# A change to a kernel

A Trainium2 kernel in raw Bass for eight cores. Each change is traced through the code before it is run; then its result is given, and at the end why.

## The inputs

From the reference program:

~~~python
kernel_name = 'mk_seq_postln_d1_jaxref_1024_78b8cc'
def setup_inputs(seed: int = 0):
    np.random.seed(seed)
    _w = jnp.asarray
    def _L0_attn_setup():
        import jax, jax.numpy as jnp
        import numpy as np
        from math import sqrt
        D_MODEL = 1024
        NUM_HEADS = 16
        MASK_VAL = -100000000.0
        def _proj_heads(x, w, h):
            d = w.shape[0] // h
            w = w.reshape(h, d, w.shape[1])
            return jnp.einsum('bsi,hdi->bhsd', x, w)
        key = jax.random.key(seed)
        k1, k2, k3, k4, k5 = jax.random.split(key, 5)
        scale = 1.0 / sqrt(D_MODEL)
        return {'in_features': jax.random.normal(k1, (2, 2048, D_MODEL), dtype=jnp.float32), 'q_proj_weight': jax.random.normal(k2, (D_MODEL, D_MODEL), dtype=jnp.float32) * scale, 'k_proj_weight': jax.random.normal(k3, (D_MODEL, D_MODEL), dtype=jnp.float32) * scale, 'v_proj_weight': jax.random.normal(k4, (D_MODEL, D_MODEL), dtype=jnp.float32) * scale, 'o_proj_weight': jax.random.normal(k5, (D_MODEL, D_MODEL), dtype=jnp.float32) * scale}
    _L0_attn_in = _L0_attn_setup()
    def _L0_ffn_setup():
        import jax, jax.numpy as jnp
        import numpy as np
        DIM = 1024
        def _reference_tuple_inner(x, W_r, W_k, W_v, mu_r, mu_k):
            B, T, C = x.shape
            x_prev = jnp.concatenate([jnp.zeros((B, 1, C), x.dtype), x[:, :-1, :]], axis=1)
            xr = mu_r * x + (1.0 - mu_r) * x_prev
            xk = mu_k * x + (1.0 - mu_k) * x_prev
            r = jax.nn.sigmoid(jnp.einsum('btc,dc->btd', xr, W_r))
            k = jnp.einsum('btc,dc->btd', xk, W_k)
            k_act = jnp.square(jax.nn.relu(k))
            out = r * jnp.einsum('btc,dc->btd', k_act, W_v)
            new_state = x[:, -1, :]
            return (out, new_state)
        key = jax.random.key(seed)
        ks = jax.random.split(key, 6)
        B, T, C = (8, 2048, DIM)
        x = jax.random.normal(ks[0], (B, T, C), dtype=jnp.float32)
        s = 1.0 / np.sqrt(C)
        W_r = jax.random.uniform(ks[1], (C, C), jnp.float32, -s, s)
        W_k = jax.random.uniform(ks[2], (C, C), jnp.float32, -s, s)
        W_v = jax.random.uniform(ks[3], (C, C), jnp.float32, -s, s)
        mu_r = jax.random.uniform(ks[4], (C,), jnp.float32)
        mu_k = jax.random.uniform(ks[5], (C,), jnp.float32)
        return {'x': x, 'W_r': W_r, 'W_k': W_k, 'W_v': W_v, 'mu_r': mu_r, 'mu_k': mu_k}
    _L0_ffn_in = _L0_ffn_setup()
    _d = {
        "L0_attn_in_features": _L0_attn_in["in_features"],
        "L0_attn_q_proj_weight": _L0_attn_in["q_proj_weight"],
        "L0_attn_k_proj_weight": _L0_attn_in["k_proj_weight"],
        "L0_attn_v_proj_weight": _L0_attn_in["v_proj_weight"],
        "L0_attn_o_proj_weight": _L0_attn_in["o_proj_weight"],
        "L0_ffn_W_r": _L0_ffn_in["W_r"],
        "L0_ffn_W_k": _L0_ffn_in["W_k"],
        "L0_ffn_W_v": _L0_ffn_in["W_v"],
        "L0_ffn_mu_r": _L0_ffn_in["mu_r"],
        "L0_ffn_mu_k": _L0_ffn_in["mu_k"],
    }
    _x0 = _d["L0_attn_in_features"]
    _d["L0_attn_in_features"] = jax.random.normal(jax.random.fold_in(jax.random.key(seed), 1), (16, 2048, 1024), dtype=_x0.dtype)
    del _x0
    return _d
~~~

## The kernel

This version passes the check below. Parts that the changes do not touch are left out, as marked.

~~~python
import numpy as np
import ml_dtypes
from contextlib import ExitStack
import concourse.bass as bass
import concourse.mybir as mybir
from concourse.bass_utils import run_bass_kernel_spmd
F32 = mybir.dt.float32
BF16 = mybir.dt.bfloat16
I32 = mybir.dt.int32
AF = mybir.ActivationFunctionType
ALU = mybir.AluOpType
SEQS = 2
T = 2048
D = 1024
NCH = 8
SPW = 512
NSP = T // SPW
G = SEQS * NSP
# ... lines 19 to 25 left out
NR = 3
# ... lines 27 to 29 left out
XALT = (1,)
DENSE = 1.75
HALF = DENSE / 2
AGE = 3.0
class Ctr:
    def __init__(self, ctx, nc, name):
        self.h = ctx.enter_context(nc.semaphore(name))
        self.v = 0
    def inc(self, instr, by, when):
        instr.then_inc(self.h, by)
        self.v += by
        return (self, self.v, when)
class Lane:
# ... lines 43 to 47 left out
    def need(self, *toks):
        for t in toks:
            if t is None:
                continue
            c, v, when = t
            self.clock = max(self.clock, when)
            if self.seen.get(c, 0) < v:
                self.e.wait_ge(c.h, v)
                self.seen[c] = v
    def done(self, instr, us=0.0):
        self.clock += us
        return self.c.inc(instr, 1, self.clock + 0.1)
    def dma(self, ctr, instr, us):
        self.clock += 0.6
        return ctr.inc(instr, 16, self.clock + us)
def build_nc():
    nc = bass.Bass("TRN2", target_bir_lowering=False)
    x_h = nc.dram_tensor("x", [SEQS, T, D], F32, kind="ExternalInput").ap()
    xt_h = nc.dram_tensor("xt", [G, 128, NCH * SPW], F32, kind="ExternalInput").ap()
    w_h = {n: nc.dram_tensor(n, [2, 128, NCH * 512], F32, kind="ExternalInput").ap()
# ... lines 68 to 76 stand in the diff
        def sb(name, shape, dt):
            return ctx.enter_context(nc.sbuf_tensor(name, shape, dt))
        def ps(name, cols):
            return ctx.enter_context(nc.psum_tensor(name, [128, cols], F32))
        PE = Lane(nc.tensor, Ctr(ctx, nc, "s_pe"))
        VE = Lane(nc.vector, Ctr(ctx, nc, "s_ve"))
        SE = Lane(nc.scalar, Ctr(ctx, nc, "s_se"))
        GP = Lane(nc.gpsimd, Ctr(ctx, nc, "s_gp"))
        SY = Lane(nc.sync, None)
        ring = [sb(f"ring{i}", [128, NCH * 512], BF16) for i in range(RING)]
        Kt = sb("Kt", [128, NPAIR * T], BF16)
        Vt = sb("Vt", [128, 16 * D], BF16)
        xT_f = sb("xT", [128, NCH * SPW // 2], F32)
        xT_s = xT_f[:].bitcast(BF16)
# ... lines 91 to 106 stand in the diff
        idf = sb("idf_s", [128, 128], F32)
        tri = sb("tri_s", [128, 128], BF16)
        ones = sb("ones", [128, 32], BF16)
        murs = sb("murs", [128, 8], F32)
        muks = sb("muks", [128, 8], F32)
        ln = {key: {n: sb(f"{n}_{key}", [128, w], F32) for n, w in
                    [("stats", 48), ("mv", 8), ("v", 4), ("h", 4), ("y", 4), ("t", 4)]} for key in "ab"}
        S = [ps(f"S{i}", 1024) for i in range(2)]
        PVb = ps("PVb", 512)
# ... lines 116 to 121 stand in the diff
        wlc = [Ctr(ctx, nc, f"wc{i}") for i in range(RING)]
        wlk = Ctr(ctx, nc, "wk")
        wst = [Ctr(ctx, nc, f"ws{i}") for i in range(RING + 2)]
        xsl = [Ctr(ctx, nc, f"xl{i}") for i in range(8)]
        dgs = [Ctr(ctx, nc, f"dg{i}") for i in range(NB)]
        ysem = [Ctr(ctx, nc, f"ys{i}") for i in range(4)]
        tok = {}
        bg = []
        def later(lane, us, fn, *needs, first=False):
            piece = (lane, us, max([0.0] + [t[2] for t in needs if t]), fn, first)
            at = sum(p[4] for p in bg) if first else len(bg)
            bg.insert(at, piece)
        def have(key):
            while key not in tok:
                bg.pop(0)[3]()
            return tok[key]
        def fill(until):
            i = 0
            while i < len(bg):
                lane, us, at, fn, first = bg[i]
                if first or at < until - AGE:
                    us = 0.0
                if max(lane.clock, at) + us <= until + 0.3:
                    bg.pop(i)
                    fn()
                    i = 0
                else:
                    i += 1
        x1l = Vt[:, 0:2 * 520 * NCH].bitcast(F32)
        tml = Kt[:, 8192:8192 + 2 * SPW * NCH].bitcast(F32)
        banks = [DB[0][:], DB[1][:]]
        bank_free = {}
        dn = [0]
        def next_bank():
            return dn[0] % len(banks)
        def dense_bank():
            b = next_bank()
            dn[0] += 1
            PE.need(bank_free.get(b))
# ... lines 161 to 185 stand in the diff
        order = [(st, 0) for st in START]
        for g in range(1, G):
            order += stages(g)
            if g + 1 < G and (g + 1) % NSP == 0:
                order += [("V0", g + 1), ("V1", g + 1)]
        order += [(st, G - 1) for st in ("O", "F", "RV")]
        uses = [w for st, _ in order for w in HALVES[st]]
# ... lines 193 to 251 left out
        def evict(t, dst, src, *frees, relu=False):
            ve = max([VE.clock, t[2]] + [f[2] for f in frees if f]) + 0.74
            se = max([SE.clock, t[2]] + [f[2] for f in frees if f]) + 0.62
            if ve <= se:
                VE.need(t, *frees)
                return VE.done(nc.vector.tensor_scalar(out=dst, in0=src, scalar1=0.0, scalar2=None,
                                                       op0=ALU.max) if relu else
                               nc.vector.tensor_copy(out=dst, in_=src), 0.74)
            SE.need(t, *frees)
            return SE.done(nc.scalar.activation(out=dst, in_=src, func=AF.Relu) if relu else
                           nc.scalar.copy(out=dst, in_=src), 0.62)
        SY.dma(cst, nc.sync.dma_start(out=idf[:], in_=idf_h), 2.0)
        SY.dma(cst, nc.sync.dma_start(out=tri[:], in_=tri_h), 2.0)
# ... lines 265 to 270 stand in the diff
                    cast_at[0] = max(cast_at[0], GP.clock) + 2.0
                    c = slice(1024 * q, 1024 * q + 1024)
                    tok[("xt", g)] = t = GP.dma(xtq[q], GP.e.dma_start(
                        out=xT[g][:, c], in_=xt_h[g][:, c]), cast_at[0] - GP.clock)
                    tok[("xtq", g, 2 * q)] = tok[("xtq", g, 2 * q + 1)] = t
            elif g < G:
                if g in XALT:
                    GP.need(tok[("vfmm", g - 3)] if g > 3 else None)
# ... lines 279 to 286 left out
        def xtile(g, u):
            if g < G - 1:
                return x1[u][:]
            return (xT_f if u < 2 else QO_f[g % 2 ^ 1])[:, D * (u % 2):D * (u % 2) + D]
        def load_x(g, u):
            s, t0 = x_rows(g, u)
# ... lines 293 to 311 left out
        def dense_mm(b, lhs, rhs, cch):
            w = 128 // groups[0]
            for r in range(0, 128, w):
                mi = nc.tensor.matmul(out=b[r:r + w], lhsT=lhs[:, r:r + w], rhs=rhs,
                                      start=(cch == 0), stop=(cch == NCH - 1))
            return mi
        def qk_item(which, g, dch, wn, rel=True):
            c = g % NSP
            def run():
                b = dense_bank()
                if wn < len(START):
                    PE.need(tok[("wq", wn, dch % 4)])
                else:
                    PE.need(have(("w", wn)))
                for cch in range(NCH):
                    if cch == NCH // 2:
                        PE.clock += HALF
                        yield
                    PE.need(tok.get(("xtq", g, cch), have(("xt", g))))
                    o = 1024 * (dch % 4) + 128 * cch
                    mi = dense_mm(banks[b], wtile(wn)[:, o:o + 128], xT[g][:, SPW * cch:SPW * cch + SPW], cch)
                t = PE.done(mi, HALF)
                xt_read(g, t)
                fill(t[2])
                if which == "Q":
                    old = tok.get(("omm", g - 2))
                    dst = QO[g % 2][:, SPW * dch:SPW * dch + SPW]
                else:
                    old = tok.get(("pair_s", g - 1, dch)) if c == 0 else None
                    dst = Kt[:, T * dch + SPW * c:T * dch + SPW * c + SPW]
                bank_free[b] = tok[(which, g, dch)] = evict(t, dst, banks[b], old)
                if dch % 4 == 3 and rel:
                    release_weight(wn, t)
            return run
        def v_item(g, half, u, wn, rel=True):
            i = 4 * (g % NSP) + u
            def run():
                b = dense_bank()
                PE.need(have(("xt", g)), have(("w", wn)) if wn >= len(START) else None)
                for cch in range(NCH):
                    if cch == NCH // 2:
                        PE.clock += HALF
                        yield
                    PE.need(tok.get(("wq", wn, cch // 2)))
                    mi = dense_mm(banks[b], xT[g][:, SPW * cch + 128 * u:SPW * cch + 128 * u + 128],
                                  wtile(wn)[:, 512 * cch:512 * cch + 512], cch)
                t = PE.done(mi, HALF)
                fill(t[2])
                bank_free[b] = tok[("V", g, half, u)] = evict(
                    t, Vt[:, D * i + 512 * half:D * i + 512 * half + 512], banks[b],
                    tok.get(("attn_mm", g - 1)) if g % NSP == 0 else None)
                xt_read(g, t)
                if u == 3 and rel:
                    release_weight(wn, t)
            return run
        def part(g, u):
            return (0, 1, 2, 3) if g < G - 1 else (0, 1) if u < 2 else (2, 3)
# ... lines 369 to 396 left out
        def ln_stats(key, g, u, half, src):
# ... lines 398 to 403 left out
            if seen.count(u) == 2:
                VE.need(t)
                tok[(key, "aggr", g)] = ta = VE.done(nc.vector.bn_aggr(
                    out=ln[key]["mv"][:, 2 * u:2 * u + 2], in_=ln[key]["stats"][:, 12 * u:12 * u + 12]), 0.25)
                if len(seen) == 2 * len(us):
                    later(VE, 3.0, lambda: ln_rstd(key, g, us), ta, first=g == G - 1)
        def ln_apply(key, g, u):
            VE.need(tok[(key, "rstd", g, part(g, u))])
            tok[(key, "x", g, u)] = t = VE.done(nc.vector.tensor_scalar(
                out=xtile(g, u), in0=xtile(g, u), scalar1=ln[key]["mv"][:, 2 * u:2 * u + 1],
# ... lines 414 to 419 stand in the diff
                    pv_unit()
                b = dense_bank()
                if g < G - 1:
                    PE.need(have(("Oall", g)))
                else:
                    PE.need(*[have(("Opair", g, tt)) for tt in range(NPAIR - 1)], tok[("Olast", u)])
                PE.need(have(("w", wn)))
                for cch in range(NCH):
                    if cch == NCH // 2:
                        PE.clock += HALF
                        yield
                    mi = dense_mm(banks[b], QO[g % 2][:, SPW * cch + 128 * u:SPW * cch + 128 * u + 128],
                                  wtile(wn)[:, 512 * cch:512 * cch + 512], cch)
                t = PE.done(mi, HALF)
                fill(t[2])
                VE.need(t, have(("x", g, u)))
                bank_free[b] = tz = VE.done(
                    nc.vector.tensor_tensor(out=xtile(g, u)[:, 512 * half:512 * half + 512],
                                            in0=banks[b], in1=xtile(g, u)[:, 512 * half:512 * half + 512],
                                            op=ALU.add), 0.75)
                later(VE, 0.7, lambda: ln_stats("a", g, u, half, tz), tz)
                if u == 3:
                    release_weight(wn, t)
                    if half == 1:
                        tok[("omm", g)] = t
                        if g == G - 2:
# ... lines 446 to 498 stand in the diff
            v = 128 * us[0]
            c0 = SPW * ch + v
            x1k = x1l[:, 520 * ch + v:520 * ch + v + n + 1]
            tmk = tml[:, SPW * ch + v:SPW * ch + v + n]
# ... lines 503 to 509 stand in the diff
                for u in us:
                    PE.need(have(("a", "x", g, u)))
                    w = 128 * (u - us[0])
                    mi = nc.tensor.transpose(out=banks[b][:, w:w + 128],
                                             in_=xtile(g, u)[:, 128 * ch:128 * ch + 128],
                                             identity=idf[:])
                t = PE.done(mi, 0.11 * len(us))
                fill(t[2])
                bank_free[b] = tc = evict(t, x1k[:, 1:n + 1], banks[b][:, 0:n], tok[("attn_mm", g)])
                def change():
                    GP.need(tc, tok[("edge", g)], tok.get(("x1l", ch)))
                    tok[("x1l", ch)] = tc
                    tt = GP.done(nc.gpsimd.tensor_tensor(
                        out=tmk, in0=x1k[:, 1:n + 1], in1=x1k[:, 0:n], op=ALU.subtract), 0.1 + n / 512)
                    later(VE, 0.1 + n / 750, lambda: mixk(tt), tt, first=True)
                def mixk(tt):
                    VE.need(tt, tok.get(("fmm", g - 1)))
                    tok[("mixed", g, us, ch)] = VE.done(nc.vector.scalar_tensor_tensor(
                        out=xk[:, c0:c0 + n], in0=tmk, scalar=muks[:, ch:ch + 1],
                        in1=x1k[:, 0:n], op0=ALU.mult, op1=ALU.add), 0.1 + n / 750)
                    later(VE, 0.1 + n / 750, mixr, first=True)
                def mixr():
                    VE.need(tok.get(("rmm", g - 1)))
                    tok[("xr", g, us, ch)] = VE.done(nc.vector.scalar_tensor_tensor(
                        out=xr[:, c0:c0 + n], in0=tmk, scalar=murs[:, ch:ch + 1],
                        in1=x1k[:, 0:n], op0=ALU.mult, op1=ALU.add), 0.1 + n / 750)
                later(GP, 0.1 + n / 512, change, tc, first=True)
                yield
            return run
        def f_item(g, kch, us, wn):
            n = 128 * len(us)
            v = 128 * us[0]
            def run():
# ... lines 543 to 550 stand in the diff
                        PE.clock += HALF * n / 512
                        yield
                    o = 1024 * (kch % 4) + 128 * cch
                    mi = dense_mm(banks[b][:, 0:n], wtile(wn)[:, o:o + 128],
                                  xk[:, SPW * cch + v:SPW * cch + v + n], cch)
# ... lines 556 to 563 stand in the diff
                if kch % 4 == 3 and us[-1] == 3:
                    release_weight(wn, t)
                    if kch == 7:
                        tok[("fmm", g)] = t
            return run
        rn = [0]
        def rv_item(g, half, u, wr_n, wv_n):
            def run_r():
                b = dense_bank()
# ... lines 573 to 580 stand in the diff
                        PE.clock += HALF
                        yield
                    mi = dense_mm(banks[b], xr[:, SPW * cch + 128 * u:SPW * cch + 128 * u + 128],
# ... lines 584 to 590 stand in the diff
                    release_weight(wr_n, t)
                    if half == 1:
                        tok[("rmm", g)] = t
            def run_v():
                b = dense_bank()
                n = tok[("rn", g, half, u)]
                for kch in range(NCH):
                    PE.need(tok[("kact", g, part(g, u), kch)])
                PE.need(have(("w", wv_n)))
                for cch in range(NCH):
                    if cch == NCH // 2:
                        PE.clock += HALF
                        yield
                    mi = dense_mm(banks[b], kact[:, SPW * cch + 128 * u:SPW * cch + 128 * u + 128],
                                  wtile(wv_n)[:, 512 * cch:512 * cch + 512], cch)
                t = PE.done(mi, HALF)
                fill(t[2])
                VE.need(t, tok[("tanh", n)])
                bank_free[b] = tg = VE.done(nc.vector.scalar_tensor_tensor(
# ... lines 610 to 616 stand in the diff
                                                       in1=xh, op0=ALU.mult, op1=ALU.add), 0.77)
                    later(VE, 0.7, lambda: ln_stats("b", g, u, half, tw), tw)
                later(VE, 0.7, resid, tg)
                if u == 3:
                    release_weight(wv_n, t)
                    if half == 1:
                        tok[("vfmm", g)] = t
                        if g + 3 in XALT:
                            later(GP, 0.5, lambda: load_xt(g + 3), t)
            return [run_r, run_v]
        def store(g, u):
            s, t0 = x_rows(g, u)
            SY.need(tok[("b", "x", g, u)])
            tok[("ystore", g, u)] = ty = SY.dma(
                ysem[u], SY.e.dma_start(out=y_h[s, t0:t0 + 128, :], in_=xtile(g, u)), 5.0)
# ... lines 632 to 636 left out
        def s_unit(g, t, js):
            unit = []
            for j in js:
                d = j - 4 * (g % NSP)
                q0 = 128 * d if d > 0 else 0
# ... lines 642 to 646 left out
                for hh in range(2):
                    r = slice(64 * hh, 64 * hh + 64)
                    mi = nc.tensor.matmul(
# ... lines 650 to 666 left out
            def mask():
                k0 = unit[0][3]
# ... lines 669 to 676 left out
        def pv_unit():
            unit = pend.pop(0)
            for (g, t, j, k, d, q0, ts) in unit:
                first, last = j == 0, j == 4 * (g % NSP) + 3
# ... lines 681 to 691 left out
            for (g, t, j, k, d, q0, ts) in unit:
                first, last = j == 0, j == 4 * (g % NSP) + 3
                PE.need(tok.get("denfree") if first else None, ready)
                p0 = 1024 * (k % NP)
                if (g, t) == (G - 1, NPAIR - 1):
                    for r in range(0, 128, 32):
                        h0 = 512 * (r // 64)
                        mi = nc.tensor.matmul(out=DEN[r:r + 32, q0:SPW], lhsT=ones[:],
# ... lines 700 to 703 left out
                for hh in range(2):
                    for m in range(2):
# ... lines 706 to 709 left out
                        mi = nc.tensor.matmul(
# ... lines 711 to 725 left out
        def last_pair(g, t, tm):
            VE.need(tm, have(("O", pn[0] - NB)))
            b = pn[0] % NB
            for u in range(4):
                c = slice(128 * u, 128 * u + 128)
                tr = VE.done(nc.vector.reciprocal(out=rb[b][:, c], in_=DEN[:, c]), 0.92)
# ... lines 732 to 756 left out
                tok[("O", n)] = to = GP.done(nc.gpsimd.tensor_tensor(
                    out=QO[g % 2][:, SPW * t:SPW * t + SPW], in0=u_s[i][:], in1=rb[b][:],
                    op=ALU.mult), 1.35)
# ... lines 760 to 763 left out
        def attn_items(g):
            out = []
            c = g % NSP
            for t in range(NPAIR):
                for j in range(0, 4 * c + 4, 2):
                    n = sum((1 if jj < 4 * c else (4 * c + 4 - jj) / 4) for jj in (j, j + 1))
                    def run(t=t, j=j):
                        unit = s_unit(g, t, (j, j + 1))
                        pend.append(unit)
                        if len(pend) > LAG:
                            pv_unit()
                    def starts(t=t, j=j):
# ... lines 776 to 779 left out
                        at = [tok[key][2] for key in [("exp", k - 2)] + own if key in tok]
# ... lines 781 to 793 left out
        def dense_items(st, g):
            wn = [take_weight() for _ in HALVES[st]]
            def at(*keys):
                def starts():
                    return max([tok[k][2] if k in tok else PE.clock + 4.0 for k in keys]
                               + [t[2] for t in [bank_free.get(next_bank())] if t])
                return starts
            if st[0] in ("Q", "K"):
                h = int(st[1])
                def free(dch):
                    ok = at(("w", wn[0]), ("xt", g))
                    def starts():
                        if st[0] == "K" and g and g % NSP == 0 and ("pv_last", g - 1, dch) not in tok:
                            return float("inf")
                        return ok()
                    return starts
                return [(DENSE, free(dch), qk_item(st[0], g, dch, wn[0]))
                        for dch in range(4 * h, 4 * h + 4)]
            if st[0] == "V":
                return [(DENSE, at(("w", wn[0]), ("xt", g)), v_item(g, int(st[1]), u, wn[0]))
                        for u in range(4)]
            if st == "O":
# ... lines 816 to 826 stand in the diff
                for u in range(4):
                    r, v = rv_item(g, h, u, wn[2 * h], wn[2 * h + 1])
                    out += [(DENSE, at(("w", wn[2 * h])), r), (DENSE, at(("w", wn[2 * h + 1])), v)]
            return out
        def last_items():
            g = G - 1
            for i in range(4):
                banks.append(S[i // 2][:, 512 * (i % 2):512 * (i % 2) + 512])
                bank_free[2 + i] = tok[("exp", bn[0] - 2 + i // 2)]
# ... lines 836 to 844 left out
            def rv(us):
# ... lines 846 to 848 left out
        def merge(att, den, halves=False):
# ... lines 850 to 854 left out
            while ia < len(att) or idn < len(den) or part_done:
                if ia == len(att):
                    turn = False
                elif not part_done and idn == len(den):
                    turn = True
                else:
                    wa = max(0.0, att[ia][1]() - PE.clock)
                    wd = 0.0 if part_done else max(0.0, den[idn][1]() - PE.clock)
                    turn = owed <= 0.0
                    if wa > wd + 0.3:
                        turn = False
                    elif wd > wa + 0.3:
                        turn = True
# ... lines 868 to 893 left out
        held = {st: take_weight() for st in START}
        def first_items(st, g):
            h = int(st[1])
            if st[0] == "V":
                return [(DENSE, at_once, v_item(g, h, u, held[st], rel=False)) for u in range(4)]
            return [(DENSE, at_once, qk_item(st[0], g, 4 * h + q, held[st], rel=g == 1)) for q in range(4)]
# ... lines 900 to 905 stand in the diff
            lists = {key: iter(dense_items(*key)) for key in stages(g)}
            merge(attn_items(g), [next(lists[key]) for key in items_of(g)], halves=g % NSP == NSP - 1)
            if g + 1 < G and (g + 1) % NSP == 0:
                while pend:
                    pv_unit()
                merge([], dense_items("V0", g + 1) + dense_items("V1", g + 1))
        while pend:
            pv_unit()
        merge([], [(DENSE, at_once, it) for it in last_items()])
        while bg:
            bg.pop(0)[3]()
        for yy in ysem:
            nc.sync.wait_ge(yy.h, yy.v)
            nc.tensor.wait_ge(yy.h, yy.v)
    return nc
_NC_CACHE = {}
def _get_nc():
    if "nc" not in _NC_CACHE:
        _NC_CACHE["nc"] = build_nc()
    return _NC_CACHE["nc"]
def _w_layout(w):
    wt = np.asarray(w, np.float32).T
# ... lines 928 to 933 left out
def kernel(L0_attn_in_features, L0_attn_q_proj_weight, L0_attn_k_proj_weight,
# ... lines 935 to 937 left out
    ws = {
# ... lines 939 to 942 left out
        "wr": _w_layout(L0_ffn_W_r),
        "wkf": _wt_layout(L0_ffn_W_k),
        "wvf": _w_layout(L0_ffn_W_v),
    }
    mur = np.ascontiguousarray(np.asarray(L0_ffn_mu_r, np.float32).reshape(8, 128).T)
    muk = np.ascontiguousarray(np.asarray(L0_ffn_mu_k, np.float32).reshape(8, 128).T)
# ... lines 949 to 954 stand in the diff
    nc = _get_nc()
    in_maps = []
    for i in range(8):
        xi = x[2 * i:2 * i + 2]
        xt = np.ascontiguousarray(
            xi.reshape(2, 4, 512, 8, 128).transpose(0, 1, 4, 3, 2).reshape(8, 128, 8 * 512))
# ... lines 961 to 967 left out
~~~

## The check

Each version is built for the chip and then run in the instruction-level simulator with its race detector on. The run must end, and the outputs must be finite and agree with the reference within bounds. A version can fail by a data race, a semaphore race, a deadlock, NaN or inf, wrong values, a read of memory that it has not written, or a refusal by the build. The simulator fills memory that was never written with NaN and refuses most reads of bytes that still belong to an earlier tile. The race detector takes semaphore waits and drains, with what follows from them, as order. Queue order serves between TensorE's matmuls and transposes, except in the row-tile case below; on another engine it does not order a compute instruction's write after an earlier compute instruction's read, whatever the distance. It also counts as data races, when nothing orders them, two engines on one PSUM bank and 32-partition quadrant, reads included; two matmuls from different row tiles of one tiling mode into one bank and quadrant; and two Pool instructions in which different Q7 cores both read or both write the same 16 partitions, the cores being counted from each operand's start partition. A wait on an engine's compute instruction covers its earlier compute instructions. Most reads of SBUF or PSUM bytes last written under another tensor's name are refused, padding included.

## Change 1, to the kernel above

~~~diff
--- before.py
+++ after.py
@@ -68,9 +68,12 @@
            for n in WNAMES}
     mur_h = nc.dram_tensor("mur", [128, 8], F32, kind="ExternalInput").ap()
     muk_h = nc.dram_tensor("muk", [128, 8], F32, kind="ExternalInput").ap()
+    murb_h = nc.dram_tensor("murb", [128, D], F32, kind="ExternalInput").ap()
+    mukb_h = nc.dram_tensor("mukb", [128, D], F32, kind="ExternalInput").ap()
     idf_h = nc.dram_tensor("idf", [128, 128], F32, kind="ExternalInput").ap()
     tri_h = nc.dram_tensor("tri", [128, 128], BF16, kind="ExternalInput").ap()
     y_h = nc.dram_tensor("y", [SEQS, T, D], F32, kind="ExternalOutput").ap()
+    lrow = nc.dram_tensor("lrow", [1, D], F32, kind="Internal").ap()
     wscr = nc.dram_tensor("wscr", [14, 128, NCH * 512], BF16, kind="Internal").ap()
     ctx = ExitStack()
     with ctx:
@@ -91,16 +94,22 @@
         QO_f = [sb(f"QO{i}", [128, NPAIR * SPW // 2], F32) for i in range(2)]
         QO = [q[:].bitcast(BF16) for q in QO_f]
         P = sb("P", [128, NP * 1024], BF16)
-        kact = sb("kact", [128, NCH * SPW], BF16)
-        xT = [kact[:] if g in XALT else xT_s for g in range(G)]
+        kact_f = sb("kact", [128, NCH * SPW // 2], F32)
+        kact = kact_f[:].bitcast(BF16)
+        xT = [kact if g in XALT else xT_s for g in range(G)]
         x1 = [sb(f"x1_{i}", [128, D], F32) for i in range(4)]
-        x1c = [sb(f"x1c{i}", [128, SPW + 1], F32) for i in range(2)]
         lastc = sb("lastc", [128, NCH], F32)
-        tmp = [sb(f"tmp{i}", [128, SPW], F32) for i in range(2)]
         xr = sb("xr", [128, NCH * SPW], BF16)
         xk = sb("xk", [128, NCH * SPW], BF16)
-        krelu = [sb(f"krelu{i}", [128, SPW], F32) for i in range(2)]
-        rbuf = [sb(f"rbuf{i}", [128, 512], F32) for i in range(NR)]
+        krelu_f = sb("krelu", [128, 2 * SPW], F32)
+        krelu = [krelu_f[:, SPW * i:SPW * i + SPW] for i in range(2)]
+        rbuf_f = sb("rbuf", [128, NR * 512], F32)
+        rbuf = [rbuf_f[:, 512 * i:512 * i + 512] for i in range(NR)]
+        dif = [kact_f[:, 0:D], rbuf_f[:, 0:D]]
+        xkt = kact[:, 2 * D:3 * D]
+        xrt = kact[:, 3 * D:4 * D]
+        mukb = sb("mukb_s", [128, D], F32)
+        murb = sb("murb_s", [128, D], F32)
         rec = [sb(f"rec{i}", [128, 256], F32) for i in range(NB)]
         rb = [sb(f"rb{i}", [128, 512], F32) for i in range(NB)]
         u_s = [sb(f"u_s{i}", [128, 512], F32) for i in range(NU)]
@@ -116,6 +125,11 @@
         DEN = ps("DEN", 512)
         DB = [ps(f"DB{i}", 512) for i in range(2)]
         cst = Ctr(ctx, nc, "cst")
+        mus = Ctr(ctx, nc, "mus")
+        shs = [Ctr(ctx, nc, f"sh{i}") for i in range(2)]
+        xks = Ctr(ctx, nc, "xks")
+        xrs = Ctr(ctx, nc, "xrs")
+        lrs = Ctr(ctx, nc, "lrs")
         xts = [Ctr(ctx, nc, f"xts{i}") for i in range(2)]
         xtq = [Ctr(ctx, nc, f"xq{i}") for i in range(4)]
         wlq = [[Ctr(ctx, nc, f"wq{i}_{q}") for q in range(4)] for i in range(6)]
@@ -161,25 +175,23 @@
             return b
         HALVES = {"K0": [("wk", 0)], "K1": [("wk", 1)], "Q0": [("wq", 0)], "Q1": [("wq", 1)],
                   "V0": [("wv", 0)], "V1": [("wv", 1)], "O": [("wo", 0), ("wo", 1)],
-                  "F": [("wkf", 0), ("wkf", 1)], "T": [],
+                  "F": [("wkf", 0), ("wkf", 1)],
                   "RV": [("wr", 0), ("wvf", 0), ("wr", 1), ("wvf", 1)]}
         def items_of(g):
             r, p, n = g - 2, g - 1, g + 1
             def of(span, text):
                 return [(st, span) for st in text.split()]
-            def pairs(ts, side):
-                return [it for two in zip(ts, side) for it in two] + ts[len(side):] + side[len(ts):]
             f, rv = (of(r, "F " * 8), of(r, "RV " * 16)) if r >= 0 else ([], [])
-            o, t = of(p, "O " * 8), of(p, "T " * 8)
+            o = of(p, "O " * 8)
             k0, k1, q0, q1, v0, v1 = [of(n, st * 4) for st in ("K0 ", "K1 ", "Q0 ", "Q1 ", "V0 ", "V1 ")]
             own_k, own_q, own_v = [of(g, st * 4) for st in ("K1 ", "Q1 ", "V1 ")]
             if n == G:
-                return f + rv + own_q + o + pairs(t, own_k + own_v) + of(p, "F " * 8 + "RV " * 16)
+                return own_q + f + rv + own_k + o + own_v + of(p, "F " * 8 + "RV " * 16)
             if n % NSP == 0:
-                return f + own_q + rv + own_k + own_v + o + q0[:2] + pairs(t, q0[2:] + q1) + k0 + k1
+                return own_q + f + rv + own_k + own_v + o + q0 + q1 + k0 + k1
             if n % NSP == NSP - 1:
-                return f + rv + k0 + o + q0 + t[:2] + v0[:1] + t[2:4] + v0[1:2] + t[4:] + v0[2:]
-            return f + rv + k0 + k1 + o + q0 + q1 + pairs(t, v0 + v1)
+                return f + rv + k0 + o + q0 + v0
+            return f + rv + k0 + k1 + o + q0 + q1 + v0 + v1
         def stages(g):
             return list(dict.fromkeys(items_of(g)))
         START = ["Q1", "K1", "K0", "Q0", "V0", "V1"]
@@ -265,6 +277,9 @@
         SY.dma(cst, nc.sync.dma_start(out=murs[:], in_=mur_h), 2.0)
         consts = SY.dma(cst, nc.sync.dma_start(out=muks[:], in_=muk_h), 2.0)
         ready = VE.done(nc.vector.memset(ones[:], 1.0))
+        def load_mu():
+            SY.dma(mus, SY.e.dma_start(out=mukb[:], in_=mukb_h), 5.0)
+            return SY.dma(mus, SY.e.dma_start(out=murb[:], in_=murb_h), 5.0)
         def load_xt(g):
             if g == 0:
                 for q in range(4):
@@ -414,6 +429,8 @@
                 scalar2=ln[key]["y"][:, u:u + 1], op0=ALU.subtract, op1=ALU.mult), 0.82)
             if key == "b":
                 later(SY, 0.6, lambda: store(g, u), t)
+            elif g < G - 1:
+                later(SY, 1.8, lambda: shift(g, u), t)
         def o_item(g, half, u, wn):
             def run():
                 while any(blk[0] == g for unit in pend for blk in unit):
@@ -446,53 +463,67 @@
                             for uu in range(2, 4):
                                 later(SY, 0.6, lambda uu=uu: load_x(g + 1, uu), t)
             return run
-        tn = [0]
         fn = [0]
-        def t_item(g, ch, us):
-            n = 128 * len(us)
-            c0 = SPW * ch + 128 * us[0]
-            def run():
-                i = tn[0]
-                tn[0] += 1
-                k = i % 2
-                if ch == 0 and us[0] == 0 and g % NSP == 0:
-                    GP.need(tok[("mix", i - 1)] if i else None)
-                    tok[("lastc", g)] = GP.done(nc.gpsimd.memset(lastc[:], 0.0), 0.1)
-                b = dense_bank()
-                for u in us:
-                    PE.need(have(("a", "x", g, u)))
-                    v = 128 * (u - us[0])
-                    mi = nc.tensor.transpose(out=banks[b][:, v:v + 128],
-                                             in_=xtile(g, u)[:, 128 * ch:128 * ch + 128],
-                                             identity=idf[:])
-                t = PE.done(mi, 0.11 * len(us))
-                fill(t[2])
-                bank_free[b] = tc = evict(t, x1c[k][:, 1:n + 1], banks[b][:, 0:n],
-                                          have(("mix", i - 2)) if i > 1 else None)
-                def change():
-                    GP.need(tc, tok.get(("lastc", g)))
-                    t0 = GP.done(nc.gpsimd.tensor_copy(out=x1c[k][:, 0:1], in_=lastc[:, ch:ch + 1]), 0.25)
-                    GP.need(t0)
-                    GP.done(nc.gpsimd.tensor_copy(out=lastc[:, ch:ch + 1],
-                                                  in_=x1c[k][:, n:n + 1]), 0.35)
-                    tt = GP.done(nc.gpsimd.tensor_tensor(
-                        out=tmp[k][:, 0:n], in0=x1c[k][:, 1:n + 1], in1=x1c[k][:, 0:n],
-                        op=ALU.subtract), 0.1 + n / 512)
-                    later(VE, 0.1 + n / 750, lambda: mixk(tt), tt)
-                def mixk(tt):
-                    VE.need(tt, tok.get(("fmm", g - 1)))
-                    tok[("mixed", g, us, ch)] = VE.done(nc.vector.scalar_tensor_tensor(
-                        out=xk[:, c0:c0 + n], in0=tmp[k][:, 0:n], scalar=muks[:, ch:ch + 1],
-                        in1=x1c[k][:, 0:n], op0=ALU.mult, op1=ALU.add), 0.1 + n / 750)
-                    later(VE, 0.1 + n / 750, mixr)
-                def mixr():
-                    VE.need(tok.get(("rmm", g - 1)))
-                    tok[("xr", g, us, ch)] = tok[("mix", i)] = VE.done(nc.vector.scalar_tensor_tensor(
-                        out=xr[:, c0:c0 + n], in0=tmp[k][:, 0:n], scalar=murs[:, ch:ch + 1],
-                        in1=x1c[k][:, 0:n], op0=ALU.mult, op1=ALU.add), 0.1 + n / 750)
-                later(GP, 0.7 + n / 512, change, tc)
-                yield
-            return run
+        def mixed_keys(g, us):
+            return [("xkt", g, u) for u in us] if g < G - 1 else [("mixed", g, us, ch) for ch in range(NCH)]
+        def shift(g, u):
+            b = u % 2
+            free = [tok.get(("dfree", b)), tok[("a", "x", g, u)]]
+            free += [tok.get(("vfmm", g - 1)), tok[("xtmm", 1)]] if b == 0 else [
+                have(("rfree", k)) for k in range(max(0, rn[0] - NR), rn[0])]
+            SY.need(*free)
+            src, dst = x1[u], dif[b]
+            edge = None
+            if u:
+                SY.dma(shs[b], SY.e.dma_start(out=dst[0:1, :], in_=x1[u - 1][127:128, :]), 3.0)
+            elif g % NSP:
+                SY.need(tok[("lrow", g - 1)])
+                SY.dma(shs[b], SY.e.dma_start(out=dst[0:1, :], in_=lrow), 3.0)
+            else:
+                GP.need(*free)
+                edge = GP.done(nc.gpsimd.memset(dst[0:1, :], 0.0), 0.8)
+            SY.dma(shs[b], SY.e.dma_start(out=dst[1:113, :], in_=src[0:112, :]), 3.0)
+            t = SY.dma(shs[b], SY.e.dma_start(out=dst[113:128, :], in_=src[112:127, :]), 3.0)
+            if u == 3:
+                tok[("lrow", g)] = SY.dma(lrs, SY.e.dma_start(out=lrow, in_=src[127:128, :]), 3.0)
+                if g == G - 2:
+                    later(SY, 0.6, last_column, tok[("lrow", g)])
+            later(GP, 2.2, lambda: differ(g, u, b, t, edge), t)
+        def last_column():
+            SY.need(tok[("lrow", G - 2)])
+            with nc.allow_non_contiguous_dma(reason="one token"):
+                tok["lastc"] = SY.dma(lrs, SY.e.dma_start(
+                    out=lastc[:], in_=lrow.rearrange("o (c p) -> p (o c)", p=128)), 4.0)
+        def differ(g, u, b, t, edge):
+            GP.need(t, edge, tok[("a", "x", g, u)])
+            td = GP.done(nc.gpsimd.tensor_tensor(out=dif[b], in0=dif[b], in1=x1[u][:],
+                                                 op=ALU.subtract), 2.2)
+            later(VE, 2.3, lambda: mixk(g, u, b, td), td)
+        def mixk(g, u, b, td):
+            VE.need(td, mu_in, tok.get("xkt"), tok.get(("vfmm", g - 1)), tok[("xtmm", 1)],
+                    tok.get(("square", fn[0] - 1)), tok.get(("square", fn[0] - 2)))
+            VE.need(VE.done(nc.vector.tensor_tensor(out=krelu_f[:], in0=dif[b], in1=mukb[:],
+                                                    op=ALU.mult), 1.15))
+            tok["tt"] = t = VE.done(nc.vector.tensor_tensor(out=xkt, in0=krelu_f[:], in1=x1[u][:],
+                                                            op=ALU.add), 1.15)
+            def turn():
+                SY.need(t, tok.get(("fmm", g - 1)))
+                tok["xkt"] = tok[("xkt", g, u)] = SY.dma(xks, SY.e.dma_start_transpose(
+                    out=xk[:].rearrange("p (c w) -> p c w", w=SPW)[:, :, 128 * u:128 * u + 128],
+                    in_=xkt), 4.0)
+            later(SY, 0.6, turn, t)
+            later(VE, 2.3, lambda: mixr(g, u, b))
+        def mixr(g, u, b):
+            VE.need(tok.get("xrt"))
+            VE.need(VE.done(nc.vector.tensor_tensor(out=dif[b], in0=dif[b], in1=murb[:], op=ALU.mult), 1.15))
+            tok[("dfree", b)] = t = VE.done(nc.vector.tensor_tensor(out=xrt, in0=dif[b], in1=x1[u][:],
+                                                                    op=ALU.add), 1.15)
+            def turn():
+                SY.need(t, tok.get(("rmm", g - 1)))
+                tok["xrt"] = tok[("xrt", g, u)] = SY.dma(xrs, SY.e.dma_start_transpose(
+                    out=xr[:].rearrange("p (c w) -> p c w", w=SPW)[:, :, 128 * u:128 * u + 128],
+                    in_=xrt), 4.0)
+            later(SY, 0.6, turn, t)
         def t_last(ch, us):
             g = G - 1
             n = 128 * len(us)
@@ -503,7 +534,7 @@
             def run():
                 b = dense_bank()
                 if ("edge", g) not in tok:
-                    GP.need(tok[("mix", tn[0] - 1)], tok[("attn_mm", g)])
+                    GP.need(have("lastc"), tok[("attn_mm", g)])
                     tok[("edge", g)] = GP.done(nc.gpsimd.tensor_copy(
                         out=x1l.rearrange("p (c w) -> p c w", w=520)[:, :, 0:1],
                         in_=lastc[:].rearrange("p (c o) -> p c o", o=1)), 0.3)
@@ -543,8 +574,10 @@
                 i = fn[0]
                 fn[0] += 1
                 b = dense_bank()
-                for ch in range(NCH):
-                    PE.need(have(("mixed", g, us, ch)))
+                for key in mixed_keys(g, us):
+                    PE.need(have(key))
+                for u in us:
+                    have(("xrt", min(g, G - 2), u))
                 PE.need(have(("w", wn)))
                 for cch in range(NCH):
                     if cch == NCH // 2:
@@ -556,8 +589,9 @@
                 t = PE.done(mi, HALF * n / 512)
                 fill(t[2])
                 bank_free[b] = tr = evict(t, krelu[i % 2][:, 0:n], banks[b][:, 0:n],
-                                          tok[("square", i - 2)] if i > 1 else None, relu=True)
-                GP.need(tr, tok.get(("vfmm", g - 1)), tok[("xtmm", g + 1)] if g + 1 in XALT else None)
+                                          tok[("square", i - 2)] if i > 1 else None, tok["tt"], relu=True)
+                GP.need(tr, tok.get(("vfmm", g - 1)),
+                        *[tok[(key, min(g, G - 2), u)] for key in ("xkt", "xrt") for u in range(4)])
                 tok[("kact", g, us, kch)] = tok[("square", i)] = GP.done(nc.gpsimd.tensor_tensor(
                     out=kact[:, SPW * kch + v:SPW * kch + v + n], in0=krelu[i % 2][:, 0:n],
                     in1=krelu[i % 2][:, 0:n], op=ALU.mult), 0.1 + n / 512)
@@ -573,8 +607,8 @@
                 n = rn[0]
                 rn[0] += 1
                 tok[("rn", g, half, u)] = n
-                for ch in range(NCH):
-                    PE.need(have(("xr", g, part(g, u), ch)))
+                for key in [("xrt", g, u)] if g < G - 1 else [("xr", g, part(g, u), ch) for ch in range(NCH)]:
+                    PE.need(have(key))
                 PE.need(have(("w", wr_n)))
                 for cch in range(NCH):
                     if cch == NCH // 2:
@@ -584,7 +618,7 @@
                                   wtile(wr_n)[:, 512 * cch:512 * cch + 512], cch)
                 t = PE.done(mi, HALF)
                 fill(t[2])
-                SE.need(t, have(("rfree", n - NR)) if n >= NR else None)
+                SE.need(t, have(("rfree", n - NR)) if n >= NR else None, tok.get(("dfree", 1)))
                 bank_free[b] = tok[("tanh", n)] = SE.done(nc.scalar.activation(
                     out=rbuf[n % NR][:], in_=banks[b], func=AF.Tanh, scale=0.5), 0.6)
                 if u == 3:
@@ -610,7 +644,7 @@
                     out=rbuf[n % NR][:], in0=rbuf[n % NR][:], scalar=1.0, in1=banks[b],
                     op0=ALU.add, op1=ALU.mult), 0.77)
                 def resid():
-                    VE.need(tg)
+                    VE.need(tg, tok.get(("lrow", g)) if u == 3 else None)
                     xh = xtile(g, u)[:, 512 * half:512 * half + 512]
                     tok[("rfree", n)] = tw = VE.done(
                         nc.vector.scalar_tensor_tensor(out=xh, in0=rbuf[n % NR][:], scalar=0.5,
@@ -816,11 +850,8 @@
                 return [(DENSE, at(("w", wn[h]), ("Oall", g), ("x", g, u)), o_item(g, h, u, wn[h]))
                         for u in range(4) for h in range(2)]
             us = part(g, 0)
-            if st == "T":
-                return [(0.7, lambda: at(("a", "x", g, 3), *([("mix", tn[0] - 2)] if tn[0] > 1 else []))(),
-                         t_item(g, ch, us)) for ch in range(NCH)]
             if st == "F":
-                return [(DENSE, at(("w", wn[kch // 4]), *[("mixed", g, us, ch) for ch in range(NCH)]),
+                return [(DENSE, at(("w", wn[kch // 4]), *mixed_keys(g, us)),
                          f_item(g, kch, us, wn[kch // 4])) for kch in range(NCH)]
             out = []
             for h in range(2):
@@ -900,6 +931,7 @@
         merge([], [it for st in START for it in first_items(st, 0)])
         for u in range(4):
             load_x(0, u)
+        mu_in = load_mu()
         merge(attn_items(0), [it for st in START for it in first_items(st, 1)])
         tok[("fmm", -1)] = tok[("rmm", -1)] = tok[("xtmm", 1)]
         for g in range(1, G):
@@ -949,6 +981,8 @@
     tri = np.triu(np.ones((128, 128), dtype=np.float32)).astype(ml_dtypes.bfloat16)
     consts = {
         "mur": mur, "muk": muk,
+        "murb": np.ascontiguousarray(np.broadcast_to(np.asarray(L0_ffn_mu_r, np.float32), (128, D))),
+        "mukb": np.ascontiguousarray(np.broadcast_to(np.asarray(L0_ffn_mu_k, np.float32), (128, D))),
         "idf": np.eye(128, dtype=np.float32),
         "tri": tri,
     }
~~~

### Trace

1. Hunks in order.
   - Dram tensors `murb`, `mukb`, `lrow` [1, 1024] are added.
   - SBUF: `x1c` and `tmp` go. `kact_f` is f32 [128, 2048]. `dif[0]` is its first 1024 columns, and `xkt`, `xrt` are bf16 columns 2048:3072 and 3072:4096. `krelu_f` and `rbuf_f` are merged tensors, with `dif[1]` on `rbuf` slots 0 and 1. `mukb`, `murb` are new.
   - Semaphores `mus`, `sh0`, `sh1`, `xks`, `xrs`, `lrs` are new.
   - `items_of`: the T stages go, and `own_q` and `own_k` move.
   - `load_mu` is added. `ln_apply` queues `shift` for g < 7.
   - `t_item` is replaced by `shift`, `last_column`, `differ`, `mixk`, `mixr` and two `turn` closures.
   - `t_last` waits on `lastc`. `f_item` and `rv_item` wait on new keys. `resid` waits on `lrow` for u = 3. Host arrays are added.

2. Space. Removed: 2·513·4 + 2·512·4 = 8200 bytes per partition. Added: 2·4096 = 8192. The merged tensors keep their sizes, so no growth results.

3. Layout of the aliases. `dif[0]` covers bytes 0:4096 of `kact`, `xkt` 4096:6144, `xrt` 6144:8192. They are disjoint and each lies under one tensor name. `dif[1]` covers bytes 0:4096 of `rbuf_f`, which has 6144.

4. Transposing DMA. The source is bf16 [128, 1024] and the destination is bf16 in SBUF, [128, 8, 128] with row step 512. It is issued from SP, one of the two HWDGE queues (SP / ACT) to which the Trainium skill (DMA: Bandwidth & Descriptors) limits it, with 2-byte elements and 128 partitions. Chunk c of the row becomes `xk[:, c, 128u:128u+128]`, which is the layout `f_item` reads. All printed transposes are on SP, so no second stream appears. Whether the builder takes the 3-D output is not decided by a printed line; no rule stated there refuses it.

5. Does `f_item` write `kact` too early? `GP.need(... tok[(key, min(g, G - 2), u)])` waits for all eight transposes. The last `dif[0]` reader is `mixr(g, 2)`, whose output feeds one of them. Ordered.

6. Does the Tanh write into `rbuf` meet `dif[1]`? The Scalar engine waits on `tok.get(("dfree", 1))`, and `f_item` has already forced `xrt` for u = 3, so the token is the current one. In the other direction, `shift` with b = 1 calls `have(("rfree", k))` for the last three. All RV items of group g−1 come before O of g in `items_of`, so the `resid` pieces exist and `have` does not empty `bg`.

7. `krelu_f`: `mixk` waits on squares fn−1 and fn−2, and eviction waits on `tok["tt"]`. If fn was raised by a half-done F item, square fn−1 is not traced yet and its eviction will wait on `tt`. This part holds.

8. `resid` overwrites `x1[u]`, which `mixr` read earlier on VE. `VE.need(tg)` waits on a later VE instruction, which covers the earlier ones. The DMA reads of `x1` lie behind `td`, on which VE waited, and `lrow` has its own wait. Closed.

9. Reuse of `dif[0]` inside one group: is `shift(g, 2)` ordered after `mixr(g, 0)`? Its wait is `free = [tok.get(("dfree", b)), ...]`, evaluated when the piece is traced. `tok[("dfree", 0)]` is set only in `mixr`, and the token needed here is the one that `mixr(g, 0)` makes. Nothing uses `have` here, so the trace order in `bg` decides.

10. Queue run by hand for g = 0. `ln_stats` queues one `ln_rstd` for all four rows; its body is left out, but the four `ln_apply` pieces follow from it. Each apply costs 0.82 µs on VE and appends `shift(g, u)`.
    - All applies queued together and taken FIFO: [a0 a1 a2 a3] becomes [s0 s1 s2 s3]. s0 appends `differ(0)` behind s3, s1 appends `differ(1)`, then s2 is traced. `differ(0)`, `mixk(0)` and `mixr(0)` are all still untraced.
    - Applies chained, each queueing the next: s2 stands at depth 3 and `mixr(0)` at depth 4 (s0, differ, mixk, mixr). s2 still comes first.
    - By the clocks: s0 is issued at T, and its DMA is modelled to land near T + 5. `differ` adds 2.2, `mixk` 2.3 and `mixr` 2.3, giving about T + 12. s2 is eligible once SY has spent about 2 × 2 µs, near T + 6.

11. Consequence. For g = 0, `tok.get(("dfree", 0))` is None at s2. For later groups it is the token of `mixr(g−1, 2)`, long satisfied. The remaining waits are `("a", "x", g, 2)` (a VE instruction traced before `mixk(0)`), `vfmm` of g−1 and `xtmm` 1. None covers `differ(g, 0)` on Pool, nor the reads `in0=dif[b]` in `mixk` and `mixr`. The DMAs `out=dst[1:113, :]` and `dst[113:128, :]` of u = 2 write `kact_f[:, 0:1024]` while `differ(0)` reads and rewrites it, unordered. u = 3 against u = 1 on `dif[1]` has the same shape, and its `rfree` waits do not touch `mixr(1)`.

12. Do even the two DMA sets of u = 0 and u = 2 have an order? Both go out from SP into the same rows, with no wait on `shs[0]` between them. The Trainium skill (DMA: Bandwidth & Descriptors) says two DMAs through the same engine are not ordered and only the completion semaphore orders them. This is a write-write race as well.

13. Related place: `mixk(u+1)` reads `tok.get("xkt")`. If it is already queued when `mixk(u)` runs, it stands ahead of `turn(u)` in `bg`, so `xkt` can be overwritten before its transpose is issued. The fault is similar but depends on the clocks.

14. Moved stages: `order` is built from the same `items_of`, so weight numbering stays consistent, and `own_q` earlier only supplies attention sooner. No fault seen there.

15. Ranking. The missing order on `dif[0]` and `dif[1]` between rows two apart arises under each `bg` order traced, already in the first group that shifts. The `xkt` fault is only possible, and a refusal of the transpose's output shape stays a lesser risk. Wrong values would follow too, but the detector should report the unordered DMA write first. The forecast is a data race.

Verdict before the run: it fails with a data race (chance of passing: 13 in 100).

### Result

The version failed with a data race.

~~~text
RaceCondition: Single-core race (core 0)
WRITE(kact) without proper synchronization with prior op WRITE(kact) which is Pool instruction #56, but this WRITE is only synchronized with Pool instructions through #49. The current op is SDMA packets on HWDGE queue of SP (qSPDynamicHW) engines 0,1,2,3,4,5,6,7,8,9,10,11,12,13,14,15 (#119 on engine 0).
Prior Instruction I-3305 :  PL Memset out=[dt.float32@kact_set:[[2048, 1], [1, 1024]]] mode=Const constant=0  update:S[s_gp]++1
Current Instruction I-3375 :  SP DMACopy out=[dt.float32@kact_set:[[2048, 1], [64, 16], [1, 64]]] in=[dt.float32@x1_1_set+130048:[[1024, 1], [64, 16], [1, 64]]] queue=qSPDynamicHW mode=Copy oob_is_err=True cce_op=AluOpType.bypass single_packet=False ant_dge_precooked=False  update:S[sh0]+=16
~~~

## Trying a fix

Steps 9 to 12: I-3375 is shift(0, 2) copying x1_1 row 127 over Pool memset #56, with SP ordered through #49 only. mixr must release each row two ahead. Step 13's turns need immediate tracing. Additionally, prev - x with x added requires factors 1 - mu, here passed from the host.

~~~diff
--- before.py
+++ after.py
@@ -430,5 +430,5 @@
             if key == "b":
                 later(SY, 0.6, lambda: store(g, u), t)
-            elif g < G - 1:
+            elif g < G - 1 and u < 2:
                 later(SY, 1.8, lambda: shift(g, u), t)
         def o_item(g, half, u, wn):
@@ -469,5 +469,5 @@
         def shift(g, u):
             b = u % 2
-            free = [tok.get(("dfree", b)), tok[("a", "x", g, u)]]
+            free = [tok.get(("dfree", b)), have(("a", "x", g, u))]
             free += [tok.get(("vfmm", g - 1)), tok[("xtmm", 1)]] if b == 0 else [
                 have(("rfree", k)) for k in range(max(0, rn[0] - NR), rn[0])]
@@ -512,5 +512,5 @@
                     out=xk[:].rearrange("p (c w) -> p c w", w=SPW)[:, :, 128 * u:128 * u + 128],
                     in_=xkt), 4.0)
-            later(SY, 0.6, turn, t)
+            turn()
             later(VE, 2.3, lambda: mixr(g, u, b))
         def mixr(g, u, b):
@@ -524,5 +524,7 @@
                     out=xr[:].rearrange("p (c w) -> p c w", w=SPW)[:, :, 128 * u:128 * u + 128],
                     in_=xrt), 4.0)
-            later(SY, 0.6, turn, t)
+            turn()
+            if u < 2:
+                later(SY, 1.8, lambda: shift(g, u + 2), t)
         def t_last(ch, us):
             g = G - 1
@@ -982,6 +984,6 @@
     consts = {
         "mur": mur, "muk": muk,
-        "murb": np.ascontiguousarray(np.broadcast_to(np.asarray(L0_ffn_mu_r, np.float32), (128, D))),
-        "mukb": np.ascontiguousarray(np.broadcast_to(np.asarray(L0_ffn_mu_k, np.float32), (128, D))),
+        "murb": np.ascontiguousarray(np.broadcast_to(1.0 - np.asarray(L0_ffn_mu_r, np.float32), (128, D))),
+        "mukb": np.ascontiguousarray(np.broadcast_to(1.0 - np.asarray(L0_ffn_mu_k, np.float32), (128, D))),
         "idf": np.eye(128, dtype=np.float32),
         "tri": tri,
~~~

Shifts 2 and 3 now exist only after mixr of rows 0 and 1, so dfree orders Pool, Vector and earlier DMAs. Tracing each turn at once makes the next row wait for its transpose, which also protects krelu_f. x + (1 - mu) * (prev - x) equals the reference. No buffer or semaphore is added. The transposed 3-D layout and hazards in left-out lines remain the main risks. Chance of passing: 66 in 100.

The patched version passed the check.

The pass confirms the repair as a whole. No run tested the ordering, the immediate `turn()` or the host factors alone, and the patched version was not run on a chip. It cures the fault: rows two apart are linked through `mixr`. It gives up the deferred issue of the transposes: SP takes each one up, waits included, as soon as its mix is traced. The aliases and transposing DMAs stay.

## Why change 1 failed

A `tok.get` on a token not yet made emits no wait, as the code of `need` shows; under a key used again by later groups, such as `("dfree", b)`, it returns an older token instead, whose wait is too early. Before the change, `evict` used `have(("mix", i - 2))`, which forced the last reader to be traced. Second rule: with prev − x as the difference and x added to the product, the difference needs the factor 1 − mu. This fault follows from the code; the reported message does not show it.

A chip would be exposed too: the Trainium skill (Trainium Architecture — The Big Picture) calls unsynced concurrent access to the same memory a real hazard.

The trace in hindsight. The forecast of a data race was right, and steps 9 to 12 reached the cause. Step 11 stressed `dst[1:113, :]` against `differ`; the reported pair lies on the one-row edge, under the same missing wait.

Step 10 is false in "about 2 × 2 µs, near T + 6": SY is charged 2·0.6 + 3·0.6 = 3.0, and with the piece's 1.8 that gives 4.8. By the same charges the copies of s0 land at T + 1.2 + 3.0 = T + 4.2, not near T + 5, so `mixr(0)` ends near T + 11. The order is unchanged. The step also rested on the left-out `ln_rstd`.

Step 4's doubt is settled: the build took the transposes.

Step 13's fault is absent from the patched version, where each `turn()` runs inside its mix, so the next `mixk` finds the current `xkt` token.

Step 7's "This part holds" goes too far. It checked `krelu_f` against the squares and the evictions, but not against the previous `mixk`, whose second instruction reads `krelu_f`. If `mixk(u+1)` is traced before both `turn(u)` and `mixr(u)`, no wait in `mixk` orders its write after that read, and queue order on the Vector engine does not serve. In the patched version the wait on the transpose covers it, because that DMA was itself issued behind the read.

Missed: `differ` forms x_prev − x, so multiplying by mu and adding x swaps the weights. The patched version passes 1 − mu from the host.

To carry over. When a change reuses a buffer through deferred pieces and takes its free token with `tok.get`, check that the piece making that token is traced before the lookup. When a subtraction's operands or the term added to the product change, redo the mixing formula.
